# A change to a kernel

A Trainium2 kernel in raw Bass. Each change is traced through the code before it is run; then its result is given, and at the end why.

## The inputs

From the reference program:

~~~python
kernel_name = 'mk_vit_tower_d2_tok_img256_r4_cf2a62'
~~~

The reference program's inputs, by name, type and shape:

~~~text
x: float32 [4, 64, 64, 64]
L0_tok_qkv_w: float32 [192, 64]
L0_tok_qkv_b: float32 [192]
L0_tok_proj_w: float32 [64, 64]
L0_tok_proj_b: float32 [64]
L0_attn_W_qkv: float32 [192, 64]
L0_attn_W_proj: float32 [64, 64]
L0_attn_b_proj: float32 [64]
L0_attn_temperature: float32 [1]
L0_ffn_route_id: int32 [64]
L0_ffn_Wi: float32 [128, 64]
L0_ffn_bi: float32 [128]
L0_ffn_Wr: float32 [2, 16, 128, 128]
L0_ffn_br: float32 [2, 16, 128]
L0_ffn_Ws: float32 [2, 1, 128, 128]
L0_ffn_bs: float32 [2, 1, 128]
L0_ffn_Wo: float32 [64, 128]
L0_ffn_bo: float32 [64]
L1_attn_Wqkv: float32 [64, 192]
L1_attn_bqkv: float32 [192]
L1_ffn_weight: float32 [1, 8, 64, 64]
L1_ffn_proj_w: float32 [8, 64]
L1_ffn_proj_b: float32 [8]
L1_ffn_scale: float32 [1, 1, 64]
~~~

## The kernel

This version passes the check below. Parts that the changes do not touch are left out, as marked.

~~~python
from contextlib import ExitStack
import numpy as np
import concourse.bass as bass
from concourse import mybir
F32 = mybir.dt.float32
BF16 = mybir.dt.bfloat16
I32 = mybir.dt.int32
ALU = mybir.AluOpType
ACT = mybir.ActivationFunctionType
AX = mybir.AxisListType
P = 128
B, H, W, C = 4, 64, 64, 64
NH, HD = 8, 8
TOK = B * H * W
TILES = TOK // P
WIN = 8
QP = 4
NQ = QP * QP
HALF = 3
KS = QP + 2 * HALF
NKL = KS * KS
NKT = WIN * WIN
PW = W + 2 * HALF
# ... lines 24 to 26 left out
TINY = 2.0 ** -126
HID, NEXP, NLAY = 128, 16, 2
NG = 8
EPS = 1e-5
ALPHA = 0.99
STRIPS = H // QP
# ... lines 33 to 35 left out
def shape_tables():
# ... lines 37 to 46 left out
    cos, sin = np.cos(ang), np.sin(ang) * np.where(d % 2 == 0, -1.0, 1.0)[:, None]
# ... lines 48 to 54 left out
    row = np.arange(P)
# ... lines 56 to 81 left out
    t["decay_q"] = np.tile((ALPHA ** (i + 1) / np.sqrt(C))[None, :], (P, 2)).astype(np.float32)
    keep = (np.arange(TOK // 256) % STRIPS != STRIPS - 1).astype(np.float32)
# ... lines 84 to 86 left out
    spread = np.zeros((P, 4, P), np.float32)
# ... lines 88 to 93 left out
def build(nc, a, out):
    ctx = ExitStack()
    with ctx:
        def sb(name, shape, dt=F32):
            return ctx.enter_context(nc.sbuf_tensor(name, shape, dt))
        def sem(name):
            return ctx.enter_context(nc.semaphore(name))
        bank = {n: ctx.enter_context(nc.psum_tensor("ps_" + n, [P, 512], F32)) for n in ("T", "J1", "AV", "OT")}
# ... lines 102 to 105 left out
        ident = sb("ident", [P, P])
        cos, sin = sb("cos", [P, 512]), sb("sin", [P, 512])
        q_mask, ones_h = sb("q_mask", [P, NH]), sb("ones_h", [P, 4, 32])
        q_rows = sb("q_rows", [P, P])
        decay, decay_q, decay_k = sb("decay", [P, P]), sb("decay_q", [P, 256]), sb("decay_k", [P, 1])
        w_qk, w_qk_swap, w_v1, w_p1 = sb("w_qk", [P, 128]), sb("w_qk_swap", [P, 128]), sb("w_v1", [P, C]), sb("w_p1", [P, C])
        w_p1_rows, b_v1, bias1 = sb("w_p1_rows", [P, 2, C]), sb("b_v1", [P, P]), sb("bias1", [P, C])
        key_shift, head_row = sb("key_shift", [P, P]), sb("head_row", [P, 2])
        top_rows, ones_32 = sb("top_rows", [P, 8, C]), sb("ones_32", [P, 2, 32])
        w_kq2, w_v2, w_p2, bias2 = sb("w_kq2", [P, P]), sb("w_v2", [P, C]), sb("w_p2", [P, 4, C]), sb("bias2", [P, C])
        temp = sb("temp", [P, 1])
        w_i, b_i = sb("w_i", [P, HID]), sb("b_i", [P, 1])
        experts = sb("experts", [P, NLAY, NEXP + 1, HID + 1])
        shared = sb("shared", [P, NLAY, HID + 1])
        w_o, b_o = sb("w_o", [P, C]), sb("b_o", [P, C])
        w_qT, w_kT, w_qk3, w_v3 = sb("w_qT", [P, P]), sb("w_kT", [P, P]), sb("w_qk3", [P, P]), sb("w_v3", [P, C])
        w_gate, b_gate = sb("w_gate", [P, P]), sb("b_gate", [P, 1])
        w_parts, lane_mask = sb("w_parts", [P, 16, 2, 4, 32], BF16), sb("lane_mask", [P, 4])
        spread_f, spread = sb("spread_f", [P, 4 * P]), sb("spread", [P, 4 * P], BF16)
        lane_sum_f, lane_sum = sb("lane_sum_f", [P, 32]), sb("lane_sum", [P, 2, 32], BF16)
        w_scale = sb("w_scale", [P, C])
        route_i, route_f, route_ok, route_x = sb("route_i", [1, 64], I32), sb("route_f", [1, 64]), sb("route_ok", [1, 64]), sb("route_x", [1, 64], I32)
        minus_half = sb("minus_half", [P, 4])
        zeros = sb("zeros", [C, HALF * PW])
        xin = sb("xin", [P, 4, C])
        xT = sb("xT", [P, 512])
        t_cos, t_sin, rot = sb("t_cos", [P, 512]), sb("t_sin", [P, 512]), sb("rot", [P, 2, 512])
        prob1, rec1, aT1 = sb("prob1", [P, 4, 512]), sb("rec1", [P, 256]), sb("aT1", [P, 512])
        top1, top1_T = sb("top1", [P, 4, 32]), sb("top1_T", [P, P], BF16)
        tile_a, tile_b = sb("tile_a", [P, 2, 1024]), sb("tile_b", [P, 2, 1024])
        q_block, v_patch = tile_a, tile_b[0:NKL, :, :].rearrange("k a (p c) -> k a p c", c=C)
        key_st, key_patch, key_rows = sb("key_st", [P, KS * PW]), sb("key_patch", [P, 2, 8 * NKL]), sb("key_rows", [P, 2, 8 * NKL])
        q_st = sb("q_st", [P, P])
        m_sb, mT = sb("m_sb", [P, P]), sb("mT", [P, 2, P], BF16)
        rec2 = sb("rec2", [P, P])
        rstd_warm = sb("table_warm", [P, 1])
        xn = sb("xn", [P, 4, C])
        xnp = sb("xnp", [P, 2, 512])
        kpad, q_sb, v_sb = sb("kpad", [C, 2, WIN * PW]), sb("q_sb", [P, 2, 512]), sb("v_sb", [P, 2, 4, C])
# ... lines 145 to 148 left out
        xn_fg, xn_r = sb("xn_fg", [P, 2, P]), sb("xn_r", [P, 2, P])
        keep = sb("keep", [P, 2, NSTRIP])
        hidT = sb("hidT", [P, 3, 256])
        w_exp = sb("w_exp", [P, NLAY, HID + 1])
        ud3, kd3, v3, sd3 = sb("ud3", [P, 256]), sb("kd3", [P, 2, P]), sb("v3", [P, 2, C]), sb("sd3", [P, 2, P])
        state = sb("state", [P, 4, C])
# ... lines 155 to 157 left out
        x_parts = [tile_a[:, :, :].rearrange("p a n -> p (a n)").bitcast(BF16), tile_b[:, :, :].rearrange("p a n -> p (a n)").bitcast(BF16)]
        PARTS = 96
        w_bin, w_rest = key_patch[0:PARTS, :, :].rearrange("p a n -> p (a n)")[:, 0:1024], key_rows[0:PARTS, :, :].rearrange("p a n -> p (a n)")[:, 0:1024]
        w_high, w_mid, w_sel = rot[0:PARTS, 0, :].bitcast(BF16), rot[0:PARTS, 1, :].bitcast(BF16), q_sb[0:PARTS, 0, :].bitcast(BF16)
        ysum, yo = sb("ysum", [P, 256]), sb("yo", [P, 2, C])
        k_d = nc.dram_tensor("k_d", (B, C, PW * PW), F32, kind="Internal").ap()
        v_d = nc.dram_tensor("v_d", (B, PW * PW, C), F32, kind="Internal").ap()
        q_d = nc.dram_tensor("q_d", (NSTRIP, P, P), F32, kind="Internal").ap()
# ... lines 166 to 171 stand in the diff
        s_parts = sem("gate_weights_split")
        s_placed = sem("gate_weights_placed")
        s_gate_w = sem("gate_weights_in")
        s_clear = sem("gate_rows_cleared")
        s_bias = sem("window_bias")
        def named(prefix, *names):
            return {n: sem(prefix + "_" + n) for n in names}
        def times(count, most=None):
            if isinstance(count, int):
                return max(min(count, most) if most else count, 0) + 1
            return count + 1
        s_settled = sem("settled")
        def settle(eng):
            eng.sem_inc(s_settled, 1)
        T1 = named("tok", "x_in", "xT_ps", "xT_sb", "qk_ps", "rope_mul", "rope", "k_ps", "k_sb", "v_ps", "v_sb", "max_ps", "max_done", "top_ps", "top_sb",
                   "scores", "exp_done", "av_done", "rec_done", "attn_out", "proj", "h_done")
        T2 = named("loc", "q_in", "k_in", "edge_in0", "edge_in1", "v_in0", "v_in1", "q_block", "k_patch", "max_ps", "max_done", "maxT", "negmax",
                   "scores", "exp_done", "av_done", "rec_done", "attn_out", "proj", "h_done")
        L = named("pre", "stats", "mv", "veps", "rstd", "xn", "xT_ps", "xT_sb", "kq_ps", "v_ps", "k_sb", "q_sb", "v_sb", "stored0", "stored1",
                  "padded", "biased")
        FF = named("ffn", "stats", "mv", "veps", "rstd", "xn", "xT_ps", "xT_sb", "w_in", "hid_ps", "hid_sb", "biased", "out_ps", "h_done")
        RT = named("ret", "stats", "mv", "veps", "rstd", "xn", "xT_ps", "xT_sb", "uv_ps", "ud", "v", "kd", "s_ps", "sd", "state", "out_ps", "h_done")
        BN = named("bin", "stats", "mv", "veps", "rstd", "xn", "xs", "g_ps", "gates", "x_ps", "xg", "x_in", "w_ps", "sign", "clip",
                   "y_part", "ysum", "y_ps", "y", "stored")
# ... lines 196 to 232 left out
        def pairs(eng, part, end=1):
            part(0, 0)
            part(0, 1)
            with eng.Fori(1, NT // 2 - end) as j:
                part(j, 0)
                part(j, 1)
            for j in range(NT // 2 - end, NT // 2):
# ... lines 240 to 243 left out
        def before(j, par):
            return (j, 0) if par == 1 else (j - 1, 1)
        NT = TOK // 512
        NS = TOK // 256
# ... lines 248 to 278 stand in the diff
                    sp.dma_start(v_d[b, at:at + HALF * PW, :].rearrange("n c -> (n c)").rearrange("(p n) -> p n", p=C), zeros[:, :]).then_inc(L["padded"], 16)
                inner = v_d[b, HALF * PW:(PW - HALF) * PW, :].rearrange("(r w) c -> r w c", w=PW)
                for at in (0, PW - HALF):
                    sp.dma_start(inner[:, at:at + HALF, :], zeros[:, 0:HALF * C].rearrange("r (w c) -> r w c", c=C)).then_inc(L["padded"], 16)
            def store_rows(b, w, par):
# ... lines 284 to 286 left out
                sp.dma_start(k_d[bass.ds(b, 1), :, bass.ds((w * WIN + HALF) * PW, WIN * PW)].rearrange("a c n -> (a c) n"),
                             kpad[:, par, :]).then_inc(L["stored%d" % par], 16)
                sp.wait_ge(L["q_sb"], times((i + 1) * 2))
                settle(sp)
                sp.dma_start(q_d[bass.ds(i * 2, 2), :, :].rearrange("t (x c) n -> c (t x) n", c=C),
# ... lines 292 to 294 left out
                for y in range(2):
                    dst = v_d[bass.ds(b, 1), bass.ds((w * WIN + HALF + y) * PW, 7 * PW), :].rearrange("a n c -> (a n) c")
# ... lines 297 to 306 left out
            def strip_in(b, s, par):
# ... lines 308 to 310 left out
                for x in range(2):
                    n = KS * PW - 32 * x
                    sp.dma_start(key_st[rows_of(x), 0:n], k_d[bass.ds(b, 1), :, bass.ds(s * (QP * PW) + 32 * x, n)].rearrange("a c n -> (a c) n")).then_inc(T2["k_in"], 16)
                sp.wait_ge(T2["q_block"], times(i))
                settle(sp)
                sp.dma_start(q_st[:, :], q_d[bass.ds(i, 1), :, :].rearrange("a r n -> (a r) n")).then_inc(T2["q_in"], 16)
                sp.wait_ge(T2["scores"], credited((i - 1) * 2))
                settle(sp)
                sp.dma_start(key_rows[EDGE[0]:C + EDGE[1] + 1, par, :], a["edge"][bass.ds(s, 1), :, :].rearrange("a x n -> (a x) n")).then_inc(T2["edge_in%d" % par], 16)
                sp.wait_ge(T2["av_done"], credited((i - 1) * 2))
                settle(sp)
                for r in range(KS):
                    src = v_d[bass.ds(b, 1), bass.ds((s * QP + r) * PW, PW), :].rearrange("a n c -> (a n) c")
                    sp.dma_start(v_patch[r * KS:(r + 1) * KS, par, :, :], bass.AP(src.tensor, src.offset, [[C, KS], [QP * C, 16], [1, C]])).then_inc(T2["v_in%d" % par], 16)
            with sp.Fori(0, B) as b:
                with sp.Fori(0, STRIPS // 2) as pair:
# ... lines 327 to 333 stand in the diff
                e = sp.value_load(route_x[0:1, bass.ds(i, 1)], min_val=0, max_val=NEXP)
                sp.dma_start(w_exp[:, :, :], experts[:, :, bass.ds(e, 1), :].rearrange("p l a n -> p l (a n)")).then_inc(FF["w_in"], 16)
            def store(i):
                sp.wait_ge(BN["y"], times(i + 1))
                settle(sp)
                sp.dma_start(o_v[:, bass.ds(i * 2, 2), :], yo[:, :, :]).then_inc(BN["stored"], 16)
            def spread_in(g, par):
                sp.wait_ge(BN["xg"], times(g + 1))
                sp.wait_ge(BN["w_ps"], times((g - 1) * 8))
                for part in range(3):
                    for n in range(4):
                        sp.dma_start(x_parts[par][32 * part:32 * (part + 1), 1024 * n:1024 * (n + 1)], xg[32 * n:32 * (n + 1), :]).then_inc(BN["x_in"], 16)
            def strips(j, par):
                if not isinstance(j, int) or j < NS:
# ... lines 348 to 352 left out
                    spread_in(g, par)
            sp.wait_ge(T2["h_done"], times(NS))
            sp.dma_start(w_bin, a["w_bin"]).then_inc(s_gate_w, 16)
            staggered(sp, strips)
# ... lines 357 to 374 stand in the diff
            def inv_std(name, q, i):
                _, _, veps, rstd = ln_sb[name]
                gp.wait_ge(q["veps"], times(i + 1))
                gp.tensor_tensor(rstd[:, :], veps[:, :], minus_half[:, 0:veps.shape[1]], ALU.pow).then_inc(q["rstd"], 1)
            with gp.Fori(0, NT) as i:
                inv_std("pre", L, i)
                gp.wait_ge(L["xn"], times((i + 1) * 4))
                settle(gp)
                gp.tensor_tensor(h[:, bass.ds(i * 4, 4), :], h[:, bass.ds(i * 4, 4), :],
                                 bias2[:, :].rearrange("p (a c) -> p a c", a=1).broadcast_to((P, 4, C)), ALU.add).then_inc(L["biased"], 1)
            gp.wait_ge(T1["scores"], times(NT * 2))
            def strip_patches(i, par):
                gp.wait_ge(T2["q_in"], times((i + 1) * 16))
                gp.wait_ge(T2["scores"], credited((i - 1) * 2))
# ... lines 389 to 404 left out
            def strips(j, par):
# ... lines 406 to 408 left out
                if e is not None:
                    inv_std("ffn", FF, e)
                    gp.wait_ge(FF["xn"], times((e + 1) * 2))
                    settle(gp)
                    gp.tensor_tensor(h[:, bass.ds(e * 2, 2), :], h[:, bass.ds(e * 2, 2), :],
                                     b_o[:, :].rearrange("p (a c) -> p a c", a=1).broadcast_to((P, 2, C)), ALU.add).then_inc(FF["biased"], 1)
                if f is not None:
                    inv_std("ret", RT, f)
            staggered(gp, strips)
        @block.tensor
        def _(pe):
            def turn(src, width, n, q, k):
                settle(pe)
                for t in range(n):
                    mm = pe.transpose(bank["T"][0:width, t * P:(t + 1) * P], src(t), ident[:, :])
# ... lines 424 to 433 stand in the diff
                pe.wait_ge(T1["x_in"], times((i + 1) * 16))
                pe.wait_ge(T1["rope_mul"], times((i - 1) * 2 + 1))
                pe.wait_ge(T1["v_sb"], times(i * 4))
                turn(lambda t: xin[:, t, :], C, 4, T1, "xT_ps")
            def tok_qk(i):
# ... lines 439 to 442 left out
                pe.matmul(bank["T"][:, :], w_qk[:, :], xT[:, :], start=True, stop=True)
                pe.matmul(bank["J1"][:, :], w_qk_swap[:, :], xT[:, :], start=True, stop=True).then_inc(T1["qk_ps"], 1)
            def tok_keys(i, par):
                pe.wait_ge(T1["rope"], times(i + 1))
                settle(pe)
                pe.matmul(bank["J1"][:, :], key_shift[:, :], rot[:, par, :], start=True, stop=True).then_inc(T1["k_ps"], 1)
# ... lines 449 to 518 left out
            def tok(j, par):
# ... lines 520 to 529 left out
                if not last or i + 1 < NT:
# ... lines 531 to 533 left out
                if not last or i + 2 < NT:
                    tok_qk(i + 2)
            tok_turn(0)
            tok_qk(0)
            tok_keys(0, 0)
            tok_v(0)
            tok_turn(1)
            tok_max(0, 0)
# ... lines 542 to 547 stand in the diff
                turn(lambda t: xn[:, t, :], C, 4, L, "xT_ps")
            def pre(j, par):
                i = j * 2 + par
                if not isinstance(i, int) or i + 1 < NT:
                    pre_turn(i + 1)
# ... lines 553 to 556 left out
                pe.matmul(bank["J1"][:, :], w_kq2[:, :], xnp[:, par, :], start=True, stop=True).then_inc(L["kq_ps"], 1)
# ... lines 558 to 601 left out
            def values(j, par, g):
                i = j * 2 + par
                if g == 0:
                    pe.wait_ge(T2["v_in%d" % par], times((j + 1) * 16 * KS))
                    pe.wait_ge(T2["attn_out"], times(i))
                pe.wait_ge(T2["exp_done"], times(i * 4 + 2 * g + 2))
                settle(pe)
                sums = bank["OT"][:, 0:P].rearrange("m (r p c) -> m p r c", r=QP, c=QP)
                attn = bank["AV"][:, :].rearrange("m (a r p c) -> m p a r c", a=4, r=QP, c=QP)
                for hd in range(4):
                    for x in range(2):
                        for e in range(2):
                            m = slice(32 * (2 * x + e), 32 * (2 * x + e + 1))
                            at = prob1[0:NKL, 2 * g + x, :].rearrange("k (p h r c) -> k h p r c", p=4, h=NH, r=QP)[:, 4 * e + hd, :, :, :]
                            pe.matmul(sums[m, 4 * g:4 * g + 4, :, :], ones_h[0:NKL, hd, :], at, start=hd == 0, stop=hd == 3)
                for u in range(4):
                    for x in range(2):
                        for e in range(2):
                            m = slice(32 * (2 * x + e), 32 * (2 * x + e + 1))
                            at = prob1[0:NKL, 2 * g + x, u * P + C * e:u * P + C * (e + 1)].rearrange("k (a r c) -> k a r c", a=4, r=QP)
                            mm = pe.matmul(attn[m, 4 * g + u, :, :, :], v_patch[:, par, 8 * x + 4 * g + u, 32 * e:32 * (e + 1)], at, start=True, stop=True)
                mm.then_inc(T2["av_done"], 1)
# ... lines 624 to 639 left out
            def strip(j, par):
                i = j * 2 + par
                first, last = isinstance(i, int) and i == 0, isinstance(i, int) and i == NS - 1
# ... lines 643 to 648 left out
                values(j, par, 0)
                if not last:
                    peak(*after(j, par), 1)
                values(j, par, 1)
                if not last:
# ... lines 654 to 660 stand in the diff
                def weights(k, half, d):
                    settle(pe)
                    for oh in range(2):
                        for a in range(2):
                            at = (2 * (k % 2) + a) * 4 + k // 2
                            mm = pe.matmul(d[:, a * 512 + oh * 256:a * 512 + (oh + 1) * 256], w_parts[:, at, oh, :, :].rearrange("r i o -> r (i o)"),
# ... lines 667 to 713 left out
                if r is not None:
# ... lines 715 to 719 left out
                    mm.then_inc(RT["xT_ps"], 1)
                if p is not None:
                    pe.wait_ge(BN["ysum"], times(p + 1))
                    pe.wait_ge(BN["y"], times(p))
                    pe.wait_ge(FF["xT_sb"], times(turns))
# ... lines 725 to 727 left out
                    for t in range(2):
                        mm = pe.matmul(bank["T"][:, 256 + t * C:256 + (t + 1) * C], ysum[:, t * P:(t + 1) * P], w_scale[:, :], start=True, stop=True)
                    mm.then_inc(BN["y_ps"], 1)
                if f is not None:
                    pe.wait_ge(FF["w_in"], times((f + 1) * 16))
                    pe.wait_ge(FF["hid_sb"], times(f * 3 + 1))
                    settle(pe)
                    pe.matmul(bank["J1"][:, 0:256], w_exp[:, 0, 0:HID], hidT[:, 0, :], start=True, stop=True).then_inc(FF["hid_ps"], 1)
                if q is not None:
                    signed(q, 2)
# ... lines 738 to 743 stand in the diff
                    for t in range(2):
                        mm = pe.matmul(bank["OT"][:, 256 + t * C:256 + (t + 1) * C], xrT[:, t * P:(t + 1) * P], w_v3[:, :], start=True, stop=True)
                    mm.then_inc(RT["uv_ps"], 1)
                if g is not None:
                    pe.wait_ge(FF["xT_sb"], times(turns))
# ... lines 749 to 752 left out
                    pe.matmul(bank["T"][:, 0:256], w_gate[:, :], xfgT[:, :], start=True, stop=True).then_inc(BN["g_ps"], 1)
# ... lines 754 to 757 left out
                if f is not None:
                    pe.wait_ge(FF["hid_sb"], times(f * 3 + 2))
                    settle(pe)
                    pe.matmul(bank["J1"][:, 0:256], w_exp[:, 1, 0:HID], hidT[:, 1, :], start=True, stop=True).then_inc(FF["hid_ps"], 1)
                if g is not None:
# ... lines 763 to 768 stand in the diff
                    mm.then_inc(BN["x_ps"], 1)
                if q is not None:
                    reduce(q, 4)
                if r is not None:
                    pe.wait_ge(RT["ud"], times(r + 1))
                    pe.wait_ge(RT["v"], times(r + 1))
                    pe.wait_ge(RT["kd"], times((r + 1) * 2))
# ... lines 776 to 778 left out
                    for t in range(2):
                        mm = pe.matmul(bank["OT"][:, 384 + t * C:384 + (t + 1) * C], kd3[:, t, :], v3[:, t, :], start=True, stop=True)
                    mm.then_inc(RT["s_ps"], 1)
                if f is not None:
                    pe.wait_ge(FF["hid_sb"], times(f * 3 + 3))
# ... lines 784 to 795 left out
                if r is not None:
                    pe.wait_ge(RT["sd"], times(r + 1))
                    pe.wait_ge(RT["state"], times((r + 1) * 2))
                    settle(pe)
                    for t in range(2):
                        pe.matmul(bank["OT"][:, 256 + t * C:256 + (t + 1) * C], sd3[:, t, :], v3[:, t, :], start=True, stop=False)
                        mm = pe.matmul(bank["OT"][:, 256 + t * C:256 + (t + 1) * C], ud3[:, t * P:(t + 1) * P], state[:, 2 * par + t, :], start=False, stop=True)
                    mm.then_inc(RT["out_ps"], 1)
                if n is not None:
                    if isinstance(n, int) and n == 0:
                        pe.wait_ge(s_placed, 13)
                        pe.wait_ge(s_clear, 2)
                    pe.wait_ge(BN["x_in"], times((n + 1) * 192))
                if q is not None:
                    signed(q, 6)
                if n is not None:
                    weights(0, 1 - par, ring(8, par))
                if q is not None:
                    reduce(q, 6)
# ... lines 815 to 822 stand in the diff
                act.activation(xT[0:C, :].rearrange("c (n r w) -> c n r w", n=8, r=WIN),
                               bank["T"][0:C, :].rearrange("c (r n w) -> c n r w", n=8, r=WIN), ACT.Copy).then_inc(T1["xT_sb"], 1)
            def tok_keys(i, par):
                act.wait_ge(T1["k_ps"], times(i + 1))
                for e in range(2):
                    act.activation(k_tok[par][:, e, :], bank["J1"][:, :], ACT.Copy, scale=head_row[:, e:e + 1]).then_inc(T1["k_sb"], 1)
            def tok_v(i, par):
                act.wait_ge(T1["v_ps"], times(i + 1))
                act.wait_ge(T1["av_done"], times(i - 1))
                for ab in range(2):
                    for e in range(2):
                        m = slice(C * ab, C * (ab + 1))
                        at = HD * (2 * e + ab)
                        act.activation(v_tok[par][m, :, 4 * e:4 * e + 4, at:at + HD],
                                       bank["T"][m, 0:256].rearrange("k (p h d) -> k p h d", p=4, d=HD)[:, :, 4 * e:4 * e + 4, :], ACT.Copy).then_inc(T1["v_sb"], 1)
            def tok(j, par):
# ... lines 839 to 846 left out
                if not last or i + 1 < NT:
                    tok_keys(i + 1, 1 - par)
                    tok_v(i + 1, 1 - par)
                if not last or i + 2 < NT:
                    tok_turned(i + 2)
            tok_turned(0)
            tok_keys(0, 0)
# ... lines 854 to 859 stand in the diff
                act.activation(xnp[0:C, par, :], bank["T"][0:C, :], ACT.Copy).then_inc(L["xT_sb"], 1)
            def pre(j, par):
                i = j * 2 + par
                if not isinstance(i, int) or i + 1 < NT:
# ... lines 864 to 866 left out
                act.activation(kpad[:, par, :].rearrange("c (r w) -> c r w", w=PW)[:, :, HALF:HALF + W],
# ... lines 868 to 930 left out
        def _(dve):
            def moments(name, q, i, src):
                stats, mv, veps, _ = ln_sb[name]
                n = stats.shape[1]
                for t in range(n):
                    dve.bn_stats(stats[:, t, :], src(t)).then_inc(q["stats"], 1)
# ... lines 937 to 941 left out
                dve.tensor_scalar(veps[:, :], mv[:, :, 1], EPS, None, ALU.add).then_inc(q["veps"], 1)
            def normalize(name, q, i, src, dst, turned, count):
                _, mv, _, rstd = ln_sb[name]
                dve.wait_ge(q["rstd"], times(i + 1))
                dve.wait_ge(turned, times(count))
                for t in range(mv.shape[1]):
                    s = src(t)
                    d = dst(t)
                    if len(d.shape) == 3:
                        s = s.rearrange("p (a c) -> p a c", a=1).broadcast_to((P, 2, C))
                    dve.tensor_scalar(d, s, mv[:, t, 0:1], rstd[:, t:t + 1], ALU.subtract, ALU.mult).then_inc(q["xn"], 1)
            def rows(t0, n):
# ... lines 954 to 982 stand in the diff
                dve.tensor_tensor(t_cos[:, :], bank["T"][:, :], cos[:, :], ALU.mult).then_inc(T1["rope_mul"], 1)
                dve.tensor_tensor(t_sin[:, :], bank["J1"][:, :], sin[:, :], ALU.mult).then_inc(T1["rope_mul"], 1)
                dve.wait_ge(T1["rope_mul"], times((i + 1) * 2))
                dve.wait_ge(T1["scores"], times((i - 1) * 2))
                dve.tensor_tensor(rot[:, par, :], t_cos[:, :], t_sin[:, :], ALU.add).then_inc(T1["rope"], 1)
            def tok_rows(i):
                dve.wait_ge(T1["proj"], times(i + 1))
                settle(dve)
                dve.tensor_tensor(rows(i * 4, 4), bank["OT"][:, 0:256].rearrange("p (t c) -> p t c", t=4),
                                  bias1[:, :].rearrange("p (a c) -> p a c", a=1).broadcast_to((P, 4, C)), ALU.add).then_inc(T1["h_done"], 1)
            def tok_normalize(i):
                dve.wait_ge(T1["av_done"], times(i + 1))
                dve.reciprocal(rec1[:, :], bank["AV"][:, 256:512]).then_inc(T1["rec_done"], 1)
# ... lines 996 to 1000 left out
            def tok_max(i):
                dve.wait_ge(T1["top_ps"], times(i))
                for j in range(4):
                    dve.wait_ge(T1["max_ps"], times(i * 2 + j // 2 + 1))
                    dve.tensor_reduce(top1[:, j, 0:NH], s_tok[j][:, :].rearrange("q (w k) -> q w k", k=NKT), AX.X, ALU.max).then_inc(T1["max_done"], 1)
            def tok(j, par):
                i = j * 2 + par
                last = isinstance(i, int)
                if not last or i + 1 < NT:
# ... lines 1010 to 1012 left out
                if not last or i + 2 < NT:
                    tok_rope(i + 2, par)
                tok_normalize(i)
            tok_rope(0, 0)
            tok_max(0)
# ... lines 1018 to 1023 stand in the diff
                i = j * 2 + par
                last = isinstance(i, int)
                if not last or i + 1 < NT:
                    pre_norm(i + 1)
                if not last or i + 2 < NT:
                    moments("pre", L, i + 2, row((i + 2) * 4))
                dve.wait_ge(L["kq_ps"], times(i + 1))
                dve.wait_ge(L["stored%d" % par], times(j * 64))
                for t in range(2):
                    dve.tensor_scalar(q_sb[C:P, par, t * 256:(t + 1) * 256].rearrange("c (p r w) -> c p r w", p=16, r=QP),
                                      bank["J1"][C:P, t * 256:(t + 1) * 256].rearrange("c (r p w) -> c p r w", p=16, r=QP),
                                      temp[C:P, :], float(HD ** -0.5), ALU.mult, ALU.mult).then_inc(L["q_sb"], 1)
            moments("pre", L, 0, row(0))
# ... lines 1037 to 1039 left out
            dve.wait_ge(L["biased"], times(NT))
# ... lines 1041 to 1051 left out
                dve.tensor_tensor(aT1[:, :].rearrange("m (a n) -> m a n", a=4), bank["AV"][:, :].rearrange("m (a n) -> m a n", a=4),
                                  rec2[:, :].rearrange("m (a n) -> m a n", a=1).broadcast_to((P, 4, P)), ALU.mult).then_inc(T2["attn_out"], 1)
            def residual(i):
                dve.wait_ge(T2["proj"], times(i + 1))
                dve.tensor_tensor(rows(i * 2, 2), bank["J1"][:, 0:128].rearrange("p (t c) -> p t c", t=2), rows(i * 2, 2), ALU.add).then_inc(T2["h_done"], 1)
# ... lines 1057 to 1059 left out
            def strip(j, par):
                i = j * 2 + par
                first, last = isinstance(i, int) and i == 0, isinstance(i, int) and i == NS - 1
# ... lines 1063 to 1067 left out
                weigh(i)
            strips_ahead(dve, front, strip)
            residual(NS - 1)
            dve.wait_ge(T2["h_done"], times(NS))
            def add_rows(i, ps, q):
# ... lines 1073 to 1078 stand in the diff
                    dve.tensor_tensor(w_rest, w_bin, w_high, ALU.subtract).then_inc(s_placed, 1)
                if j == 1:
                    dve.wait_ge(s_placed, 5)
                    dve.tensor_copy(w_mid, w_rest).then_inc(s_placed, 1)
                    dve.tensor_copy(w_sel[0:32, :], w_high[0:32, :]).then_inc(s_placed, 1)
                if j == 2:
                    dve.wait_ge(s_placed, 7)
                    dve.tensor_tensor(w_sel[64:96, :], w_rest[64:96, :], w_mid[64:96, :], ALU.subtract).then_inc(s_placed, 1)
                    dve.tensor_copy(w_sel[32:64, :], w_mid[32:64, :]).then_inc(s_placed, 1)
                if j == 3:
                    dve.wait_ge(s_placed, 9)
                if j in (3, 4):
                    for lane in (2 * j - 6, 2 * j - 5):
                        dve.tensor_scalar(w_parts[0:PARTS, :, :, lane, :], w_sel.rearrange("p (n h o) -> p n h o", n=16, h=2),
                                          lane_mask[0:PARTS, lane:lane + 1], None, ALU.mult).then_inc(s_placed, 1)
# ... lines 1094 to 1105 stand in the diff
                    dve.tensor_scalar(sgn[:, 1, :], unit(1, par)[:, :], -TINY, TINY, ALU.max, ALU.min).then_inc(BN["clip"], 1)
                if b is not None:
                    dve.wait_ge(RT["out_ps"], times(b + 1))
                    dve.tensor_tensor(rows(b * 2, 2), bank["OT"][:, 256:384].rearrange("p (t c) -> p t c", t=2), rows(b * 2, 2), ALU.add).then_inc(RT["h_done"], 1)
                    dve.wait_ge(RT["h_done"], times(b + 1))
                    settle(dve)
# ... lines 1112 to 1117 stand in the diff
                    dve.tensor_tensor(yo[:, :, :], bank["T"][:, 256:256 + 2 * C].rearrange("p (t c) -> p t c", t=2), rows(p * 2, 2), ALU.add).then_inc(BN["y"], 1)
                if e is not None:
                    normalize("ffn", FF, e, row(e * 2), lambda t: xn_fg[:, t, 0:C], FF["xT_ps"], turns)
                if b is not None:
                    normalize("bin", BN, b, row(b * 2), lambda t: xn_fg[:, t, C:P], FF["xT_ps"], turns)
                if r is not None:
                    dve.wait_ge(RT["uv_ps"], times(r + 1))
                    dve.tensor_tensor(ud3[:, :], bank["OT"][:, 0:256], decay_q[:, :], ALU.mult).then_inc(RT["ud"], 1)
                if g is not None:
                    dve.wait_ge(BN["g_ps"], times(g + 1))
                    dve.wait_ge(BN["xg"], times(g))
                    dve.tensor_scalar(gates[:, :], bank["T"][:, 0:256], b_gate[:, 0:1], 0.0, ALU.add, ALU.is_gt).then_inc(BN["gates"], 1)
                    dve.wait_ge(BN["x_ps"], times(g + 1))
                    dve.wait_ge(BN["gates"], times(g + 1))
                    dve.wait_ge(BN["x_in"], times(g * 192))
                    dve.tensor_tensor(xg[:, :].rearrange("r (n t) -> r n t", n=4), ring(5, par)[:, :].rearrange("r (n t) -> r n t", n=4),
                                      gates[:, :].rearrange("r (a t) -> r a t", a=1).broadcast_to((P, 4, 256)), ALU.mult).then_inc(BN["xg"], 1)
                if r is not None:
                    dve.wait_ge(RT["s_ps"], times(r + 1))
                    dve.wait_ge(RT["state"], times(r * 2))
                    dve.scalar_tensor_tensor(out=state[:, 2 * par + 1, :], in0=state[:, 2 * par, :], scalar=float(ALPHA ** P),
                                             in1=bank["OT"][:, 384:384 + C], op0=ALU.mult, op1=ALU.add).then_inc(RT["state"], 1)
                    dve.tensor_tensor(sd3[:, :, :], bank["OT"][:, 0:256].rearrange("p (t n) -> p t n", t=2),
                                      decay[:, :].rearrange("p (a n) -> p a n", a=1).broadcast_to((P, 2, P)), ALU.mult).then_inc(RT["sd"], 1)
                    dve.wait_ge(RT["state"], times(r * 2 + 1))
                    settle(dve)
                    dve.scalar_tensor_tensor(out=state[:, (2 * par + 2) % 4, :], in0=state[:, 2 * par + 1, :], scalar=keep[:, 1, bass.ds(r, 1)],
                                             in1=bank["OT"][:, 384 + C:512], op0=ALU.mult, op1=ALU.add).then_inc(RT["state"], 1)
                if f is not None:
                    dve.wait_ge(FF["out_ps"], times(f + 1))
                    dve.wait_ge(FF["biased"], times(f + 1))
                    settle(dve)
                    dve.tensor_tensor(rows(f * 2, 2), bank["J1"][:, 0:128].rearrange("p (t c) -> p t c", t=2), rows(f * 2, 2), ALU.add).then_inc(FF["h_done"], 1)
                    dve.wait_ge(FF["h_done"], times(f + 1))
                    settle(dve)
                    moments("ret", RT, f, row(f * 2))
# ... lines 1154 to 1160 stand in the diff
    return np.concatenate([w, b[None, :]], 0)
def kernel(x, L0_tok_qkv_w, L0_tok_qkv_b, L0_tok_proj_w, L0_tok_proj_b, L0_attn_W_qkv, L0_attn_W_proj, L0_attn_b_proj,
           L0_attn_temperature, L0_ffn_route_id, L0_ffn_Wi, L0_ffn_bi, L0_ffn_Wr, L0_ffn_br, L0_ffn_Ws, L0_ffn_bs, L0_ffn_Wo,
           L0_ffn_bo, L1_attn_Wqkv, L1_attn_bqkv, L1_ffn_weight, L1_ffn_proj_w, L1_ffn_proj_b, L1_ffn_scale):
    import concourse.bacc as _bacc
# ... lines 1166 to 1171 left out
    order = C * (use // 2) + (4 * (use % 2) + j) * HD + d
    arr["w_qk"] = _with_bias(w[order].T, b[order])
# ... lines 1174 to 1184 left out
    arr["w_p2"] = np.tile(np.where(part, n(L0_attn_W_proj).T[:, None, :], np.float32(0.0)), (2, 1, 1))
# ... lines 1186 to 1196 left out
    arr["w_gate"] = np.pad(np.tile(n(L1_ffn_proj_w).T, (1, P // NG)), ((C, 0), (0, 0)))
    arr["b_gate"] = np.tile(n(L1_ffn_proj_b), P // NG).reshape(P, 1)
# ... lines 1199 to 1214 left out
~~~

## The check

Each version is built for the chip and then run in the instruction-level simulator with its race detector on. The run must end, and the outputs must be finite and agree with the reference within bounds. A version can fail by a data race, a semaphore race, a deadlock, NaN or inf, wrong values, a read of memory that it has not written, or a refusal by the build. The simulator fills memory that was never written with NaN and refuses most reads of bytes that still belong to an earlier tile.

## Change 1, to the kernel above

~~~diff
--- before.py
+++ after.py
@@ -166,6 +166,9 @@
         x_v = a["x"].rearrange("b (t y) w c -> (y w) (b t) c", y=2)
         o_v = out.rearrange("b (t p) c -> p (b t) c", p=P)
         s_w = sem("weights_loaded")
+        s_later = sem("later_weights_loaded")
+        s_shared = sem("shared_expert_made")
+        s_qk = sem("query_key_product")
         s_const = sem("constants_made")
         s_prep = sem("experts_combined")
         s_route = sem("routes_ready")
@@ -248,31 +251,34 @@
         block = ctx.enter_context(nc.Block())
         @block.sync
         def _(sp):
-            loads = [(ident[:, :], a["ident"]), (cos[:, :], a["cos"]), (sin[:, :], a["sin"]), (q_mask[:, :], a["q_mask"]),
-                     (ones_h[:, :, :], a["ones_h"]), (q_rows[:, :], a["q_rows"]), (m_sb[:, :], a["m_init"]), (decay[:, :], a["decay"]),
-                     (decay_q[:, :], a["decay_q"]), (key_rows[:, 0, :], a["key_rows"]), (key_rows[:, 1, :], a["key_rows"]),
-                     (decay_k[:, :], a["decay_k"]), (w_qk[:, :], a["w_qk"]), (w_qk_swap[:, :], a["w_qk_swap"]), (w_v1[:, :], a["w_v1"]),
-                     (w_p1[:, :], a["w_p1"]), (w_p1_rows[:, :, :], a["w_p1_rows"]), (b_v1[:, :], a["b_v1"]), (top_rows[:, :, :], a["top_rows"]), (key_shift[:, :], a["key_shift"]), (head_row[:, :], a["head_row"]),
-                     (w_kq2[:, :], a["w_kq2"]), (w_v2[:, :], a["w_v2"]), (w_p2[:, :, :], a["w_p2"]), (bias2[:, :], a["b_p2"].broadcast_to((P, C))),
-                     (temp[:, :], a["temp"].broadcast_to((P, 1))), (w_i[:, :], a["w_i"]), (b_i[:, :], a["b_i"]),
-                     (shared[:, :, :], a["shared"]), (w_o[:, :], a["w_o"]), (b_o[:, :], a["b_o"].broadcast_to((P, C))),
-                     (w_qT[:, :], a["w_qT"]), (w_kT[:, :], a["w_kT"]), (w_v3[:, :], a["w_v3"]), (w_gate[:, :], a["w_gate"]), (b_gate[:, :], a["b_gate"]),
-                     (lane_mask[:, :], a["lane_mask"]), (spread_f[:, :], a["spread"]),
-                     (lane_sum_f[:, :], a["lane_sum"]), (w_scale[:, :], a["w_scale"]),
-                     (route_i[:, :], a["route"]), (keep[:, :, :], a["keep"]), (experts[:, :, 0:NEXP, :], a["experts"])]
-            for stage in (T1, T2, L, FF, RT, BN):
-                for signal in stage.values():
-                    sp.sem_inc(signal, 1)
-            for dst, src in loads:
-                sp.dma_start(dst, src).then_inc(s_w, 16)
-            assert len(loads) == NLOADS
+            loads = [(ident[:, :], a["ident"]), (cos[:, :], a["cos"]), (sin[:, :], a["sin"]), (w_qk[:, :], a["w_qk"]),
+                     (w_qk_swap[:, :], a["w_qk_swap"]), (w_v1[:, :], a["w_v1"]), (w_p1[:, :], a["w_p1"]), (w_p1_rows[:, :, :], a["w_p1_rows"]),
+                     (b_v1[:, :], a["b_v1"]), (top_rows[:, :, :], a["top_rows"]), (key_shift[:, :], a["key_shift"]), (head_row[:, :], a["head_row"])]
+            later = [(q_mask[:, :], a["q_mask"]), (ones_h[:, :, :], a["ones_h"]), (q_rows[:, :], a["q_rows"]), (m_sb[:, :], a["m_init"]),
+                     (decay[:, :], a["decay"]), (decay_q[:, :], a["decay_q"]), (key_rows[:, 0, :], a["key_rows"]),
+                     (key_rows[:, 1, :], a["key_rows"]), (decay_k[:, :], a["decay_k"]), (w_kq2[:, :], a["w_kq2"]), (w_v2[:, :], a["w_v2"]),
+                     (w_p2[:, :, :], a["w_p2"]), (bias2[:, :], a["b_p2"].broadcast_to((P, C))), (temp[:, :], a["temp"].broadcast_to((P, 1))),
+                     (w_i[:, :], a["w_i"]), (b_i[:, :], a["b_i"]), (shared[:, :, :], a["shared"]), (w_o[:, :], a["w_o"]),
+                     (b_o[:, :], a["b_o"].broadcast_to((P, C))), (w_qT[:, :], a["w_qT"]), (w_kT[:, :], a["w_kT"]), (w_v3[:, :], a["w_v3"]),
+                     (w_gate[:, :], a["w_gate"]), (b_gate[:, :], a["b_gate"]), (lane_mask[:, :], a["lane_mask"]), (spread_f[:, :], a["spread"]),
+                     (lane_sum_f[:, :], a["lane_sum"]), (w_scale[:, :], a["w_scale"]), (route_i[:, :], a["route"]), (keep[:, :, :], a["keep"]),
+                     (experts[:, :, 0:NEXP, :], a["experts"])]
+            assert len(loads) == NFIRST and len(later) == NLATER
             def x_in(i):
                 sp.wait_ge(T1["xT_ps"], times(i))
                 sp.dma_start(xin[:, :, :], x_v[:, bass.ds(i * 4, 4), :]).then_inc(T1["x_in"], 16)
+            for signal in T1.values():
+                sp.sem_inc(signal, 1)
+            x_in(0)
+            for dst, src in loads:
+                sp.dma_start(dst, src).then_inc(s_w, 16)
+            for n, (dst, src) in enumerate(later):
+                sp.dma_start(dst, src).then_inc(s_later, 16)
+                if n % 8 == 7 and n < 24:
+                    x_in(n // 8 + 1)
+            with sp.Fori(4, NT) as i:
+                x_in(i)
             sp.wait_ge(s_const, NCONST)
-            x_in(0)
-            with sp.Fori(1, NT) as i:
-                x_in(i)
             for b in range(B):
                 for at in (0, (PW - HALF) * PW):
                     sp.dma_start(k_d[b, :, at:at + HALF * PW], zeros[:, :]).then_inc(L["padded"], 16)
@@ -327,7 +333,7 @@
                     strip_in(b, pair * 2, 0)
                     strip_in(b, pair * 2 + 1, 1)
             sp.wait_ge(s_prep, 2)
-            sp.wait_ge(s_route, 4)
+            sp.wait_ge(s_route, 3)
             def weights_in(i):
                 sp.wait_ge(FF["hid_sb"], times(i * 3))
                 settle(sp)
@@ -357,18 +363,30 @@
             sp.wait_ge(BN["stored"], times(16 * NS))
         @block.gpsimd
         def _(gp):
-            fills = [(xT[:, :], 0.0), (xnp[:, :, :], 0.0), (xT[C:C + 1, :], 1.0),
-                     (xn_fg[:, :, :], 0.0), (xn_r[:, :, :], 0.0), (xn_r[:, :, C:C + 1], 1.0), (kd3[:, :, :], 0.0), (minus_half[:, :], -0.5), (zeros[:, :], 0.0),
-                     (kpad[:, :, :], 0.0), (tile_b[:, :, :], 0.0), (state[:, :, :], 0.0),
-                     (w_parts[:, :, :, :, :], 0.0), (experts[:, :, NEXP:NEXP + 1, :], 0.0),
-                     (top1[:, :, :], 0.0), (ones_32[:, :, :], 0.0), (ones_32[0:C, 0, 0:HD], 1.0), (ones_32[C:P, 0, HD:2 * HD], 1.0),
-                     (ones_32[0:C, 1, 2 * HD:3 * HD], 1.0), (ones_32[C:P, 1, 3 * HD:4 * HD], 1.0)]
+            fills = [(xT[:, :], 0.0), (xT[C:C + 1, :], 1.0), (tile_b[:, :, :], 0.0), (top1[:, :, :], 0.0), (ones_32[:, :, :], 0.0),
+                     (ones_32[0:C, 0, 0:HD], 1.0), (ones_32[C:P, 0, HD:2 * HD], 1.0), (ones_32[0:C, 1, 2 * HD:3 * HD], 1.0),
+                     (ones_32[C:P, 1, 3 * HD:4 * HD], 1.0), (experts[:, :, NEXP:NEXP + 1, :], 0.0), (xnp[:, :, :], 0.0), (xn_fg[:, :, :], 0.0),
+                     (xn_r[:, :, :], 0.0), (xn_r[:, :, C:C + 1], 1.0), (kd3[:, :, :], 0.0), (minus_half[:, :], -0.5), (zeros[:, :], 0.0),
+                     (kpad[:, :, :], 0.0), (state[:, :, :], 0.0), (w_parts[:, :, :, :, :], 0.0)]
             assert len(fills) == NCONST
             for n, (dst, value) in enumerate(fills):
                 if n:
                     gp.wait_ge(s_const, n)
                 gp.memset(dst, value).then_inc(s_const, 1)
             gp.wait_ge(s_const, NCONST)
+            for stage in (T2, L):
+                for signal in stage.values():
+                    gp.sem_inc(signal, 1)
+            gp.wait_ge(s_later, 16 * NLATER)
+            gp.tensor_tensor(shared[:, :, 0:HID], shared[:, :, 0:HID],
+                             ident[:, :].rearrange("p (a n) -> p a n", a=1).broadcast_to((P, NLAY, P)), ALU.add).then_inc(s_shared, 1)
+            gp.wait_ge(s_shared, 1)
+            for l in range(NLAY):
+                if l:
+                    gp.wait_ge(s_prep, l)
+                gp.tensor_tensor(experts[:, l, :, :], experts[:, l, :, :],
+                                 shared[:, l, :].rearrange("p (a n) -> p a n", a=1).broadcast_to((P, NEXP + 1, HID + 1)), ALU.add).then_inc(s_prep, 1)
+            gp.wait_ge(s_prep, NLAY)
             def patches(buf):
                 v = buf[:, :]
                 return bass.AP(v.tensor, v.offset, [list(v.ap[0]), [QP, 8], [PW, KS], [1, KS]])
@@ -424,10 +442,11 @@
                 mm.then_inc(q[k], 1)
             pe.sem_inc(T2["scores"], CREDIT)
             pe.sem_inc(T2["av_done"], CREDIT)
-            pe.wait_ge(s_w, 16 * NLOADS)
-            pe.wait_ge(s_const, NCONST)
-            pe.wait_ge(s_prep, 2)
-            pe.matmul(bank["AV"][:, C:C + P], w_qT[:, :], w_kT[:, :], start=True, stop=True)
+            for stage in (FF, RT, BN):
+                for signal in stage.values():
+                    pe.sem_inc(signal, 1)
+            pe.wait_ge(s_w, 16 * NFIRST)
+            pe.wait_ge(s_const, NFIRST_CONST)
             pe.matmul(bank["AV"][:, 0:C], b_v1[:, :], w_p1[:, :], start=True, stop=True).then_inc(s_bias, 1)
             pe.wait_ge(s_bias, 2)
             def tok_turn(i):
@@ -542,6 +561,8 @@
             tok_qk(1)
             pairs(pe, tok)
             tok_project(NT - 1)
+            pe.wait_ge(s_later, 16 * NLATER)
+            pe.wait_ge(s_const, NCONST)
             def pre_turn(i):
                 pe.wait_ge(L["xn"], times((i + 1) * 4))
                 pe.wait_ge(L["xT_sb"], times(i))
@@ -654,7 +675,7 @@
                     turn_maxima(i + 1)
             strips_ahead(pe, front, strip)
             project(NS - 1)
-            pe.wait_ge(s_placed, 3)
+            pe.matmul(bank["AV"][:, C:C + P], w_qT[:, :], w_kT[:, :], start=True, stop=True).then_inc(s_qk, 1)
             def strips(j, par):
                 f, r, g, n, q, p = (inside(j - k) for k in (1, 2, 4, 5, 6, 7))
                 turns = min(max(j, 0), NSTRIP + 3) if isinstance(j, int) else j
@@ -738,6 +759,8 @@
                     weights(4, par, unit(4, par))
                     reduce(q, 2)
                 if r is not None:
+                    if isinstance(r, int) and r == 0:
+                        pe.wait_ge(s_qk, 2)
                     pe.wait_ge(RT["xT_sb"], times(r + 1))
                     settle(pe)
                     pe.matmul(bank["OT"][:, 0:256], w_qk3[:, :], xrT[:, :], start=True, stop=True)
@@ -763,6 +786,8 @@
                     if q is not None:
                         signed(q, 4)
                     pe.wait_ge(BN["xs"], times(g + 1))
+                    if isinstance(g, int) and g == 0:
+                        pe.wait_ge(s_placed, 3)
                     settle(pe)
                     for m in range(4):
                         mm = pe.matmul(ring(5, par)[:, m * 256:(m + 1) * 256], spread[:, m * P:(m + 1) * P], xs[:, :], start=True, stop=True)
@@ -815,8 +840,8 @@
             staggered(pe, strips)
         @block.scalar
         def _(act):
-            act.wait_ge(s_w, 16 * NLOADS)
-            act.wait_ge(s_const, NCONST)
+            act.wait_ge(s_w, 16 * NFIRST)
+            act.wait_ge(s_const, NFIRST_CONST)
             act.activation(rstd_warm[:, :], ident[:, 0:1], ACT.Exp)
             def tok_turned(i):
                 act.wait_ge(T1["xT_ps"], times(i + 1))
@@ -854,6 +879,8 @@
             tok_v(0, 0)
             tok_turned(1)
             pairs(act, tok)
+            act.wait_ge(s_later, 16 * NLATER)
+            act.wait_ge(s_const, NCONST)
             def pre_turned(i, par):
                 act.wait_ge(L["xT_ps"], times(i + 1))
                 act.wait_ge(L["v_ps"], times(i - 1))
@@ -954,29 +981,22 @@
                 return h[:, bass.ds(t0, n), :]
             def row(t0):
                 return lambda t: h[:, bass.ds(t0 + t, 1), :].rearrange("p a c -> p (a c)")
-            dve.wait_ge(s_w, 16 * NLOADS)
-            dve.wait_ge(s_const, NCONST)
-            dve.tensor_copy(route_f[:, :], route_i[:, :]).then_inc(s_parts, 1)
-            dve.tensor_tensor(shared[:, :, 0:HID], shared[:, :, 0:HID],
-                              ident[:, :].rearrange("p (a n) -> p a n", a=1).broadcast_to((P, NLAY, P)), ALU.add).then_inc(s_route, 1)
-            dve.wait_ge(s_route, 1)
-            for l in range(NLAY):
-                dve.tensor_tensor(experts[:, l, :, :], experts[:, l, :, :],
-                                  shared[:, l, :].rearrange("p (a n) -> p a n", a=1).broadcast_to((P, NEXP + 1, HID + 1)), ALU.add).then_inc(s_prep, 1)
-            dve.tensor_scalar(route_ok[:, :], route_i[:, :], 0.0, None, ALU.is_ge).then_inc(s_route, 1)
-            dve.wait_ge(s_route, 2)
-            dve.scalar_tensor_tensor(out=route_ok[:, :], in0=route_i[:, :], scalar=float(NEXP), in1=route_ok[:, :], op0=ALU.is_lt, op1=ALU.mult).then_inc(s_route, 1)
-            dve.wait_ge(s_route, 3)
-            dve.scalar_tensor_tensor(out=route_f[:, :], in0=route_i[:, :], scalar=-float(NEXP), in1=route_ok[:, :], op0=ALU.add, op1=ALU.mult).then_inc(s_parts, 1)
-            dve.wait_ge(s_parts, 2)
-            dve.tensor_scalar(route_x[:, :], route_f[:, :], float(NEXP), None, ALU.add).then_inc(s_route, 1)
-            dve.tensor_copy(spread[:, :], spread_f[:, :]).then_inc(s_placed, 1)
-            dve.tensor_copy(lane_sum[:, 0, :], lane_sum_f[:, :]).then_inc(s_placed, 1)
-            dve.tensor_scalar(lane_sum[:, 1, :], lane_sum_f[:, :], 1.0 / TINY, None, ALU.mult).then_inc(s_placed, 1)
+            dve.wait_ge(s_w, 16 * NFIRST)
+            dve.wait_ge(s_const, NFIRST_CONST)
             dve.wait_ge(s_bias, 1)
-            dve.tensor_copy(w_qk3[:, :], bank["AV"][:, C:C + P])
             dve.tensor_copy(bias1[:, :], bank["AV"][:, 0:C]).then_inc(s_bias, 1)
             dve.wait_ge(s_bias, 2)
+            def routes():
+                dve.wait_ge(s_later, 16 * NLATER)
+                dve.wait_ge(s_const, NCONST)
+                dve.tensor_copy(route_f[:, :], route_i[:, :]).then_inc(s_parts, 1)
+                dve.tensor_scalar(route_ok[:, :], route_i[:, :], 0.0, None, ALU.is_ge).then_inc(s_route, 1)
+                dve.wait_ge(s_route, 1)
+                dve.scalar_tensor_tensor(out=route_ok[:, :], in0=route_i[:, :], scalar=float(NEXP), in1=route_ok[:, :], op0=ALU.is_lt, op1=ALU.mult).then_inc(s_route, 1)
+                dve.wait_ge(s_route, 2)
+                dve.scalar_tensor_tensor(out=route_f[:, :], in0=route_i[:, :], scalar=-float(NEXP), in1=route_ok[:, :], op0=ALU.add, op1=ALU.mult).then_inc(s_parts, 1)
+                dve.wait_ge(s_parts, 2)
+                dve.tensor_scalar(route_x[:, :], route_f[:, :], float(NEXP), None, ALU.add).then_inc(s_route, 1)
             def tok_rope(i, par):
                 dve.wait_ge(T1["qk_ps"], times(i + 1))
                 dve.wait_ge(T1["rope"], times(i))
@@ -1018,6 +1038,7 @@
             tok_rope(1, 1)
             pairs(dve, tok)
             tok_rows(NT - 1)
+            routes()
             def pre_norm(i):
                 normalize("pre", L, i, row(i * 4), lambda t: xn[:, t, :], L["xT_ps"], i)
             def pre(j, par):
@@ -1073,6 +1094,11 @@
                 dve.tensor_tensor(rows(i * 2, 2), bank[ps][:, 0:128].rearrange("p (t c) -> p t c", t=2), rows(i * 2, 2), ALU.add).then_inc(q["h_done"], 1)
             def gate_weights(j):
                 if j == 0:
+                    dve.tensor_copy(spread[:, :], spread_f[:, :]).then_inc(s_placed, 1)
+                    dve.tensor_copy(lane_sum[:, 0, :], lane_sum_f[:, :]).then_inc(s_placed, 1)
+                    dve.tensor_scalar(lane_sum[:, 1, :], lane_sum_f[:, :], 1.0 / TINY, None, ALU.mult).then_inc(s_placed, 1)
+                    dve.wait_ge(s_qk, 1)
+                    dve.tensor_copy(w_qk3[:, :], bank["AV"][:, C:C + P]).then_inc(s_qk, 1)
                     dve.wait_ge(s_gate_w, 16)
                     dve.tensor_copy(w_high, w_bin).then_inc(s_placed, 1)
                     dve.wait_ge(s_placed, 4)
@@ -1094,12 +1120,6 @@
             def strips(j, par):
                 e, f, r, b, g, q, p = (inside(j - k) for k in (0, 1, 2, 3, 4, 6, 7))
                 turns = min(max(j, 0), NSTRIP + 3) if isinstance(j, int) else j
-                if r is not None:
-                    normalize("ret", RT, r, row(r * 2), lambda t: xn_r[:, t, 0:C], RT["xT_ps"], r)
-                    dve.wait_ge(RT["s_ps"], times(r))
-                    dve.wait_ge(RT["xn"], times((r + 1) * 2))
-                    dve.tensor_scalar(kd3[:, 0, 0:C + 1], xn_r[:, 0, 0:C + 1], decay_k[:, :], None, ALU.mult).then_inc(RT["kd"], 1)
-                    dve.tensor_scalar(kd3[:, 1, 0:C + 1], xn_r[:, 1, 0:C + 1], decay_k[:, :], keep[:, 0, bass.ds(r, 1)], ALU.mult, ALU.mult).then_inc(RT["kd"], 1)
                 if q is not None:
                     dve.wait_ge(BN["w_ps"], times(q * 8 + 2))
                     dve.wait_ge(BN["y_part"], times(q * 8 - 2))
@@ -1112,6 +1132,12 @@
                     moments("bin", BN, b, row(b * 2))
                 if e is not None:
                     moments("ffn", FF, e, row(e * 2))
+                if r is not None:
+                    normalize("ret", RT, r, row(r * 2), lambda t: xn_r[:, t, 0:C], RT["xT_ps"], r)
+                    dve.wait_ge(RT["s_ps"], times(r))
+                    dve.wait_ge(RT["xn"], times((r + 1) * 2))
+                    dve.tensor_scalar(kd3[:, 0, 0:C + 1], xn_r[:, 0, 0:C + 1], decay_k[:, :], None, ALU.mult).then_inc(RT["kd"], 1)
+                    dve.tensor_scalar(kd3[:, 1, 0:C + 1], xn_r[:, 1, 0:C + 1], decay_k[:, :], keep[:, 0, bass.ds(r, 1)], ALU.mult, ALU.mult).then_inc(RT["kd"], 1)
                 if p is not None:
                     dve.wait_ge(BN["y_ps"], times(p + 1))
                     dve.wait_ge(BN["stored"], times(p * 16))
@@ -1154,7 +1180,7 @@
                 if isinstance(j, int):
                     gate_weights(j)
             staggered(dve, strips)
-NLOADS = 43
+NFIRST, NLATER, NFIRST_CONST = 12, 31, 9
 NSTRIP = TOK // 256
 NCONST = 20
 def _with_bias(w, b):
~~~

### Trace

1. The diff, in order.
 - New semaphores `s_later`, `s_shared`, `s_qk`.
 - sp: 43 loads split into `loads` on `s_w` and `later` on `s_later`. Only the T1 base increments stay on sp. `x_in(0)` moves ahead, `x_in(1..3)` fall among the later loads, and `Fori(4, NT)` follows. `s_route` wait 4 becomes 3.
 - gp: fills reordered. T2 and L base increments, and the `shared`/`experts` sums, move here.
 - pe: FF, RT, BN base increments; waits `NFIRST`, `NFIRST_CONST`; q/k product into `bank["AV"][:, C:C+P]` moves after `project(NS - 1)`; waits on `s_qk` and `s_placed` move into `strips`.
 - act: two early waits, two waits before the pre stage.
 - dve: `routes()` after the token stage; `spread`, `lane_sum`, `w_qk3` copies in `gate_weights(0)`; the `r` block moves behind `q`, `b`, `e`.
 - Constants 12, 31, 9.

2. Counts. `loads` holds ident, cos, sin, w_qk, w_qk_swap, w_v1, w_p1, w_p1_rows, b_v1, top_rows, key_shift, head_row: 12. `later` runs q_mask to experts: 31, so 43 in all. Fills 1 to 9 are xT, its ones row, tile_b, top1 and five of ones_32. The list has 9 + 11 = 20 entries. Both asserts hold.

3. Does the first stage read anything now later? The printed pe, act and dve token lines read xin, ident, w_qk, w_qk_swap, key_shift, cos, sin, head_row, bias1. All but xin, which `x_in` loads, are in the first group or made from it. The ones row of xT is fill 2. `v_tok` is only partly written by act, so it needs a zeroed base; its 1024-column shape matches a `tile_b` half, fill 3, but the alias is left out. Lines 449 to 518 are left out as well.

4. Can sp lock while placing `x_in` among the loads? `x_in(0)` waits `xT_ps` >= 1, sp's own base. `x_in(1)`, after n=7, waits 2, and pe's first turn needs only `s_w` 192, `s_const` 9, `s_bias` 2, `x_in` 17 and T1 bases from sp. The bias matmul gives `s_bias` 1 and dve gives 2 from first-group data. `x_in(2)` and `x_in(3)` wait 3 and 4, from turns 1 and 2, which use token work only as printed. The loop then has i=4 wait 5 and i=31 wait 32. No engine waits `s_later` before its token stage except gp, which the printed token lines do not need. No cycle.

5. gp reads `ident` but waits only `gp.wait_ge(s_later, 16 * NLATER)`, while `ident` is counted by `s_w`. Is that read unordered? The Trainium skill, in "DMA: Bandwidth & Descriptors", says DMAs are not ordered by sharing a queue.
 The other route is causal. Later loads with n >= 8 are issued only after `x_in(1)` saw `T1["xT_ps"]` = 2. Of that 2, sp gave 1 and pe's transpose gave 1, and pe passed `pe.wait_ge(s_w, 16 * NFIRST)` first. `s_later` = 496 requires every later DMA, those included. So `ident` has landed, and the transitive chain closes the read.

6. The gp sums. `shared` has landed; its sum gives `s_shared` 1, which is waited. `experts` l=0 gives `s_prep` 1, l=1 waits 1 and gives 2. Row `NEXP` is a gp fill closed by `s_const` 20; rows 0..15 come with `s_later`. All operands are fp32 SBUF, legal for gp. The sp reads of `experts` follow `s_prep` 2. pe's dropped `s_prep` wait protected no printed pe read of `experts`.

7. Base increments for L and T2 come from gp after `s_const` reaches 20, so an engine past `s_const` is not ordered behind them. Can a wait be met by a wrong mix? dve's first `moments("pre", L, 0)` gives four `stats`; a wait for the four is 5, which needs gp's one as well (that wait line is left out). gp waits `veps` 2 after its own base. `normalize` waits `rstd` 2, both increments by gp in order, so everything behind it sees all bases: `L["xT_ps"]` >= 1, pe's `L["xn"]` >= 5, `stored0` >= 1. sp's `padded` increments add to gp's 1; the wait is left out. For T2, sp's `q_block` >= 1 is met first by gp's base, and gp's `q_in` 17 is 16 plus its own 1.
 `T2["scores"]` and `T2["av_done"]` take CREDIT from pe as well. Real increments come behind the L stage, hence behind both.

8. FF, RT, BN bases are issued by pe before its first wait. dve and act reach those stages behind many pe signals. sp's first `FF["hid_sb"]` wait of 1 is met by pe's base. No alternative increment arises.

9. `routes()`: route_i has landed, `s_route` counts 1, 2, 3, and sp waits 3. `route_f` is written by the copy, then by the `scalar_tensor_tensor`. "PSUM — Partial Sum Buffer" in the Trainium skill calls the VectorE queue strict FIFO. Between the two writes dve waits `s_route` 1 and 2, given by instructions behind the copy. The reader waits `s_parts` 2.

10. The AV product. `project(NS - 1)` consumes `aT1`, which dve made from AV under `attn_out`. The project's wait is left out, though its operand requires that result. After it pe writes AV and gives `s_qk` 1. dve at j=0 waits 1, copies, gives 2. pe at r=0, j=2, waits 2 before the `w_qk3` matmul. A pe user of AV in q sections begins at j=6, behind that wait. dve's j=0 copies also need the w_bin DMA only after `w_qk3`, so pe's wait is met.

11. `s_placed`: spread 1, lane_sum 2 and 3, w_high 4, with `wait_ge(s_placed, 4)` as before. pe waits 3 at g=0, j=4, immediately before the `spread` matmul. `lane_sum` is for `reduce`, q=0 at j=6, behind `s_placed` 13 at n=0, j=5. `spread_f` is covered by dve's `s_later` wait.

12. Does moving `r` on dve lock with pe? At j, dve now first waits `BN["w_ps"]` q*8+2, `y_part` q*8-2 and `RT["out_ps"]` for b=j-3. `out_ps` for b was issued by pe at j-1 as its r block. weights(0) for q is at pe's j-1 tail; weights(4) sits between signed(2) and reduce(2), so weights(1) by the same pattern sits near signed(7), at the head of j; that line is left out. `y_part` up to q*8-2 belongs to strip q-1. None needs this trip's `xn_r`. The p block, whose `y_ps` pe issues after the ret turn, stays behind `r`.
 At j=2: e=2 moments, then r=0 normalize on `rstd` 2 from gp's trip 1. At j=40 the same offsets hold; in the drain b, q, p run without r.

13. Data in the moved block: `xn_r` and `kd3` have the same readers, and `RT["s_ps"]` times(r) still precedes the `kd3` writes. b touches rows(b) and e reads rows(e), separate from rows(r). OT columns 256:384 are read by b before `xn_r` is produced, so pe's new write is held further back than before.

14. Weighing: no certain fault was met. The riskiest access is gp's `ident` read, closed by `x_in(1)` through pe's `s_w` wait. Next is the dve order against hidden pe lines. Residual risk lies in those and in how the detector treats the split base increments. The forecast is a pass.

Verdict before the run: it passes the check (chance of passing: 79 in 100).

### Result

The version failed with a semaphore race.

~~~text
SemaphoreRace: DVE (I-7541) waits for semaphore $153 pre_stats >= 2, which can be met by Pool (I-1173) (incremented it to 1), DVE (I-7536) (incremented it to 2) and also by DVE (I-7536) (incremented it to 2), DVE (I-7537) (incremented it to 3), DVE (I-7538) (incremented it to 4), DVE (I-7539) (incremented it to 5): on hardware the wait may pass after either.
~~~

## Trying a fix

The message says DVE's wait for `pre_stats` >= 2 can be met by Pool's increment (to 1) plus DVE I-7536 (to 2), or by DVE's own I-7536 and I-7537. Pool's is the base from the new `for stage in (T2, L)` loop, which runs after all 20 fills. `moments("pre", L, 0, row(0))` comes after `routes()`, but the `s_const` wait there covers only the fills, so DVE may count two results before the base arrives. Step 7 missed this: the wait is 2, not 5. A repair can order the base before something that every user has waited for. Inside the fill loop, ahead of fill 10, `s_const` 20 covers it for sp, pe, act and dve, for T2 too, and `NFIRST_CONST` = 9 is not held back. The FF, RT and BN bases already precede pe's bias matmul.

~~~diff
--- before.py
+++ after.py
@@ -373,9 +373,10 @@
                 if n:
                     gp.wait_ge(s_const, n)
+                if n == NFIRST_CONST:
+                    for stage in (T2, L):
+                        for signal in stage.values():
+                            gp.sem_inc(signal, 1)
                 gp.memset(dst, value).then_inc(s_const, 1)
             gp.wait_ge(s_const, NCONST)
-            for stage in (T2, L):
-                for signal in stage.values():
-                    gp.sem_inc(signal, 1)
             gp.wait_ge(s_later, 16 * NLATER)
             gp.tensor_tensor(shared[:, :, 0:HID], shared[:, :, 0:HID],
~~~

The bases now precede fills 10 to 20 in Pool's program, and `s_const` 20 needs those fills. DVE passes it in `routes()`, pe and act before their pre stages, and sp before `padded`, so no later count can lack a base. All totals stay the same, and the new position adds no wait. The remaining risk is a second fault hidden so far, in the moved DVE `r` block or in left-out waits on `s_placed` or AV. Chance of passing: 80 in 100.

The patched version passed the check.

The run confirms the patch, which cures the fault; it was not run on a chip. The order added is the order that was missing, and Pool still issues the `T2` and `L` bases, so no part of the change is given up. The sp queue beside the `T1` bases would also serve, but takes back that move. The message lists I-7536 to I-7539 as DVE's own set, not just "I-7536 and I-7537"; those two suffice by arithmetic.

## Why change 1 failed

DVE's wait for `pre_stats` >= 2 can be met with Pool's base or without it, and nothing orders that base against the wait. An increment that a wait did not count is safe when it is ordered after the wait, or after the increments that the wait counted. Pool's base is ordered after neither. Had it been ordered before the wait, the count would always have included it, which is the order that the patch makes.

Before the change sp issued all base increments before any weight DMA, and PE, ACT and DVE each waited `s_w` for all of those DMAs.

Not run on a chip. A late base can only make a wait need more real increments, never fewer. Pool reaches its increments without needing this stage, so by the code likely only the checker objects.

The trace in hindsight. Step 7 saw that an engine past `s_const` "is not ordered behind them", then closed with "a wait for the four is 5, which needs gp's one as well". That threshold was assumed for a line left out; even if a wait for 5 follows, the wait for 2 comes first.

The printed loop puts `.then_inc(q["stats"], 1)` on each `bn_stats`, so DVE's own results can stand in for a base that is still to come from another queue. The step had to find an order between that base and each wait in which other increments could fill in for it, or the increments that the wait counted. The ordering the step relied on for DVE, `normalize` waiting on `rstd`, comes after the `stats` waits and could not cover them. Checking DVE's path into the stage against Pool's printed order, memsets and then `sem_inc`, would have left the question open.

Step 14 repeated the error: it ranked the `ident` read first and mentioned the split bases only as residual risk. The counts 12, 31, 20, `s_route` 3 and `x_in` 17 hold. The `ident` ordering of step 5 also stands in the patched version.

To carry over. When base increments of a semaphore move to another engine, check for each wait that other increments could fill in for the base. The usual cure is that the waiting engine has first waited for a signal given after the base. A base that the wait did not count is also safe if it is ordered after the wait or after the increments that the wait counted. A signal that can complete before the base is issued does not put the base before the wait.
